# A change to a kernel

A Trainium2 kernel in raw Bass. Each change is traced through the code before it is run; then its result is given, and at the end why.

## The inputs

From the reference program:

~~~python
kernel_name = 'mk_conv_attn_hybrid_d2_conv_nhwc256_8cb289'
~~~

The reference program's inputs, by name, type and shape:

~~~text
x: float32 [8, 32, 32, 256]
L0_conv_conv_w: float32 [3, 3, 256, 192]
L0_conv_conv_b: float32 [192]
L0_conv_qkv_w: float32 [256, 192]
L0_conv_qkv_b: float32 [192]
L0_conv_attn_w: float32 [64, 64]
L0_conv_attn_b: float32 [64]
L0_conv_key_rel_w: float32 [63, 8]
L0_conv_key_rel_h: float32 [63, 8]
L1_attn_W_q: float32 [256, 128]
L1_attn_W_k: float32 [256, 128]
L1_attn_W_v: float32 [256, 128]
L1_attn_W_o: float32 [128, 256]
L1_attn_b_o: float32 [256]
L1_ffn_Wr: float32 [256, 8]
L1_ffn_br: float32 [8]
L1_ffn_W1: float32 [8, 256, 512]
L1_ffn_b1: float32 [8, 512]
L1_ffn_W2: float32 [8, 512, 256]
L1_ffn_b2: float32 [8, 256]
L1_ffn_gamma: float32 [256]
L1_ffn_beta: float32 [256]
~~~

## The kernel

This version passes the check below. Parts that the changes do not touch are left out, as marked.

~~~python
import concourse.bass as bass
from concourse import mybir
from contextlib import ExitStack
f32 = mybir.dt.float32
f32r = mybir.dt.float32r
ALU = mybir.AluOpType
ACT = mybir.ActivationFunctionType
AX = mybir.AxisListType
P = 128
B, H, W, C = 8, 32, 32, 256
TOK = H * W
TT = TOK // P
KC = C // P
# ... lines 14 to 18 left out
HALF = TOK // 2
# ... lines 20 to 24 left out
E, F, TOPK = 8, 512, 2
FC = F // P
FIRST = B // 2
def bits(ap):
    return ap.bitcast(f32)
# ... lines 30 to 43 left out
def convolutions(nc, x, conv_w, conv_b, qkv_w, qkv_b, rel_w, rel_h, q_all, bd_hi, bd_lo, hl, rel_stored, mixT_d, kq_d, rel_d, va_d):
    with ExitStack() as ctx:
        sb = lambda name, shape, dt=f32: ctx.enter_context(nc.sbuf_tensor(name, shape, dt))
        sem = lambda name: ctx.enter_context(nc.semaphore(name))
        ident = sb("c_ident", [P, P])
# ... lines 49 to 64 left out
        own = sb("c_own", [P, 2, GROUPS, HG])
# ... lines 66 to 84 left out
        vT = sb("c_vT", [P, TOK])
# ... lines 86 to 88 left out
        w_loaded, w_split, consts = sem("c_w_loaded"), sem("c_w_split"), sem("c_consts")
# ... lines 90 to 108 left out
        before = lambda b: FIRST * len(UNITS) + (b - FIRST) * len(UNITS_REL) if later(b) else b * len(UNITS)
# ... lines 110 to 118 left out
        def rel_bank(u):
            return acc[u][:].rearrange("p (i b n) -> p i b n", i=4, b=FIRST)
# ... lines 121 to 130 stand in the diff
            def _(sp):
                def load(p):
# ... lines 133 to 152 left out
                def image(b, ahead):
# ... lines 154 to 163 left out
                    sp.dma_start(mixT_d[b, 1, 0:CONV_OUT - P], cst[0:CONV_OUT - P, 1, :]).then_inc(cst_stored, 16)
# ... lines 165 to 168 left out
                    if later(b):
                        sp.wait_ge(unit_read[bank(b, "rel", RU - 1)], read(b, "rel", RU - 1))
# ... lines 171 to 179 stand in the diff
                sp.wait_ge(va_stored, 16 * GROUPS * (B + 1))
            @block.gpsimd
            def _(pool):
# ... lines 183 to 462 left out
def attention(nc, q_all, bd_hi, bd_lo, shared, first_stored, kq_d, rel_d, va_d, att_d, w1, w2, w_d):
# ... lines 464 to 468 left out
    with ExitStack() as ctx:
        sb = lambda name, shape, dt=f32: ctx.enter_context(nc.sbuf_tensor(name, shape, dt))
        sem = lambda name: ctx.enter_context(nc.semaphore(name))
        ident = sb("a_ident", [P, P])
# ... lines 473 to 476 left out
        nmax = sb("a_nmax", [P, HG, TT])
        mrow = sb("a_mrow", [2 * TT, HG // 2, P], f32r)
        sm = [ctx.enter_context(nc.psum_tensor(f"a_sm{i}", [P, TOK], f32)) for i in range(2)]
        made = sem("a_made")
        built = [sem(f"a_built{i}") for i in range(BUFS)]
        loaded = [sem(f"a_loaded{i}") for i in range(BUFS)]
# ... lines 483 to 597 left out
            def _(sp):
                load_queries(sp, 0, 0)
                sp.wait_ge(built[0], 1)
                load_keys(sp, 0, 0)
                sp.wait_ge(first_stored, 32 * len(RELS))
                load_queries(sp, 1, 1)
                sp.wait_ge(built[1], 1)
                load_keys(sp, 1, 1)
                for r, (wh, g) in enumerate(RELS):
                    sp.wait_ge(rel_lo, RU * (r + 1))
                    for part in range(2):
                        sp.dma_start(rel_d[FIRST:B, g, wh, part].rearrange("b p n -> p b n"), bits(hl[r % 2][:, part])).then_inc(rel_stored[r], 16)
                maxima(sp, 0, 0, True)
                for stored in rel_stored:
                    sp.wait_ge(stored, 32)
            @block.gpsimd
            def _(pool):
                nc.gpsimd.memset(ones_hot[:], 0.0)
                pool.drain()
                xs, ys = [[0, H // 2], [-1, W]], [[-1, H // 2], [0, W]]
                for base, pattern in ((ROW_W[0], xs), (ROW_W[1], xs), (ROW_H[0], ys), (ROW_H[1], ys), (ROW_M, [[0, HALF]])):
                    nc.gpsimd.affine_select(out=ones_hot[:], in_=ones_hot[:], compare_op=ALU.not_equal, fill=1.0, base=-base,
                                            pattern=pattern, channel_multiplier=1)
                    pool.drain()
                nc.gpsimd.sem_inc(made, 1)
                make_identity(nc, pool, ident[:], made)
                for n in range(2):
                    double_queries(pool, n, n)
            @block.scalar
            def _(act):
                for r, (wh, g) in enumerate(RELS):
                    if r == 1:
                        act.wait_ge(made, 1)
                        for h in range(HG):
                            last = nc.scalar.activation(kf[1][:, h].rearrange("p (a n) -> p a n", a=2), both_halves, ACT.Copy)
                        last.then_inc(built[1], 1)
                        act.wait_ge(first_stored, 32 * len(RELS))
                    elif r:
                        act.wait_ge(rel_stored[r - 2], 32)
                    for n in range(RU):
                        act.wait_ge(rel_done, r * RU + n + 1)
                        nc.scalar.activation(rel_target(hl[r % 2][:, 0], wh, n), rel_ps[n % BANKS][:], ACT.Copy).then_inc(rel_hi, 1)
            @block.vector
            def _(dve):
                dve.wait_ge(made, 1)
                for h in range(HG):
                    last = nc.vector.tensor_copy(kf[0][:, h].rearrange("p (a n) -> p a n", a=2), both_halves)
                last.then_inc(built[0], 1)
                for what, i, n in order:
                    if what == "rel":
                        dve.wait_ge(rel_hi, i * RU + n + 1)
                        wh = RELS[i][0]
                        nc.vector.tensor_tensor(rel_target(hl[i % 2][:, 1], wh, n), rel_ps[n % BANKS][:],
                                                rel_target(bits(hl[i % 2][:, 0]), wh, n), ALU.subtract).then_inc(rel_lo, 1)
                    elif what == "logits":
                        logits_max(dve, 0, n, 0, n)
                    else:
                        first_pass_maxima(dve, 0, True, i)
# ... lines 656 to 684 left out
        probs = bits(shared[:])
# ... lines 686 to 688 left out
        with nc.Block() as block:
# ... lines 690 to 705 left out
                def period(n, j, more, ahead):
                    if ahead:
                        load(n + 2, (j + 2) % BUFS)
                    if not (isinstance(n, int) and n == 0):
                        store(n - 1)
                    if more:
                        maxima(sp, n + 1, (j + 1) % BUFS, ahead)
# ... lines 713 to 762 left out
                def period(n, j, more, ahead):
                    for u in range(NS):
                        t, h, half = u // (2 * HG), u // 2 % HG, u % 2
                        act.wait_ge(st_done, n * NS + u + 1)
                        if h == half == 0:
                            act.wait_ge(pv_done, n * 2 * TT + 2 * t + 2)
                        nc.scalar.activation(probs[:, t % 2, h, half * HALF:(half + 1) * HALF], st[half][:], ACT.Exp
                                             ).then_inc(exp_done, 1)
                        if u in (3, 7) and not (isinstance(n, int) and n == 0):
                            copy_out(n - 1, u // 4)
# ... lines 773 to 776 left out
            def _(dve):
                def period(n, j, more, ahead):
                    if more:
                        first_pass_maxima(dve, n + 1, ahead)
                all_groups(dve, period)
            @block.tensor
            def _(pe):
# ... lines 784 to 818 left out
                pe.sem_inc(exp_done, 2)
                pe.sem_inc(pv_done, 4)
                pe.sem_inc(out_ready, 2)
# ... lines 822 to 828 stand in the diff
        sem = lambda name: ctx.enter_context(nc.semaphore(name))
        QT = TT // 2
        ident = sb("b_ident", [P, P])
# ... lines 832 to 852 left out
        vT32 = sb("b_vT32", [P, HALF])
        v_sb = [sb(f"b_v{s}", [P, TT, U]) for s in range(2)]
        nmax, ssum, rsum = sb("b_nmax", [P, TT]), sb("b_ssum", [P, TT]), sb("b_rsum", [P, TT])
# ... lines 856 to 867 stand in the diff
        sums_loaded = [sem(f"b_sums_loaded{i}") for i in range(2)]
        sums_inv, sums_stored = sem("b_sums_inv"), sem("b_sums_stored")
# ... lines 870 to 877 left out
        s_done, max_ready, exp_done = sem("b_s_done"), sem("b_max_s"), sem("b_exp_done")
# ... lines 879 to 886 stand in the diff
        HI_STEPS = B_STEPS[2:]
# ... lines 888 to 909 left out
        def period(b, s, before, after):
            steps = []
            for i in range(TT):
                steps.append(("scores", i, b, s))
                steps += [(what, k, b + d, s if d == 0 else 1 - s) for what, k, d in BETWEEN[i]
                          if d == 0 or (d == 1 and after) or (d == -1 and before)]
            return steps
# ... lines 917 to 926 stand in the diff
        pair = lambda t: slice(2 * t, 2 * t + 2)
# ... lines 928 to 930 left out
        with nc.Block() as block:
            @block.sync
            def _(sp):
# ... lines 934 to 953 left out
                def load_x(n, s, j, wait=True):
# ... lines 955 to 957 left out
                    sp.dma_start(xb[s][:, j * QT:(j + 1) * QT, :], x_v[n, :, j * QT:(j + 1) * QT, :]).then_inc(x_loaded[j], 16)
                def store_t(n, j):
                    sp.wait_ge(c_read, n * NCS + c_at("out", 2 * j + 1) + 2)
                    sp.nop(nofuse=True)
                    sp.dma_start(t_v[n, :, j * QT:(j + 1) * QT, :], t_sb[j][:]).then_inc(t_stored[j], 16)
                def store_v(n, j):
# ... lines 964 to 971 stand in the diff
                        if after:
# ... lines 973 to 998 left out
                    load_sums(b)
# ... lines 1000 to 1006 stand in the diff
                    sp.wait_ge(x_loaded[j], 16)
                    load_x(1, 1, j, False)
                sp.wait_ge(sums_stored, 32)
                for j in range(2):
# ... lines 1011 to 1029 stand in the diff
                nc.gpsimd.memset(wp[:], 0.0).then_inc(consts, 1)
                make_identity(nc, pool, ident[:], consts)
                def run(steps):
                    for what, k, n, s in steps:
                        if what == "var":
                            pool.wait_ge(var_ready, n * 2 + k + 1)
                            nc.gpsimd.tensor_tensor(rstd[:, k], var[:, k], power[:], ALU.pow).then_inc(rstd_ready, 1)
                        if what == "vvar":
                            pool.wait_ge(vart_ready, n * 2 + k + 1)
                            nc.gpsimd.tensor_tensor(rstdt[:, k], vart[:, k], power[:], ALU.pow).then_inc(rstdt_ready, 1)
                all_images(pool, run)
            @block.scalar
            def _(act):
                def run(steps):
                    for what, k, n, s in steps:
# ... lines 1045 to 1067 left out
                        elif what == "grow":
                            j, i = k // QT, k % QT
                            nc.scalar.activation(xb[s][:, k, :], xb[s][:, k, :], ACT.Identity, bias=shift[s][:, j, i:i + 1],
                                                 scale=grow[s][:, j, i:i + 1]).then_inc(grown_ready, 1)
# ... lines 1072 to 1079 left out
                        elif what == "v":
                            act.wait_ge(a_done, n * NA + a_at("v", k) + 1)
                            nc.scalar.activation(vT32[:], a_ps[:], ACT.Copy).then_inc(a_read, 1)
                        elif what == "vt":
                            act.wait_ge(a_done, n * NA + a_at("vt", k) + 1)
                            nc.scalar.activation(v_sb[s][:, k * QT:(k + 1) * QT, :], a_ps[:].rearrange("p (t u) -> p t u", u=U),
                                                 ACT.Copy).then_inc(a_read, 1)
                        elif what == "turn":
# ... lines 1088 to 1098 stand in the diff
                    for h in range(HG):
                        act.dma_start(wp[32 * h:32 * h + DH, g], attn_w[(g * HG + h) * DH:(g * HG + h + 1) * DH]).then_inc(proj_loaded, 16)
                act.dma_start(pb[DK:P], attn_b.rearrange("(p a) -> p a", a=1)).then_inc(proj_loaded, 16)
                for i, w in enumerate((w_q, w_k, w_v)):
                    act.dma_start(w_st[:, :, i], w.rearrange("(k p) u -> p k u", p=P)).then_inc(w_loaded, 16)
                act.dma_start(wo[:], w_o).then_inc(w_loaded, 16)
                act.dma_start(bo[:], b_o.rearrange("(a c) -> a c", a=1).to_broadcast([P, C])).then_inc(w_loaded, 16)
# ... lines 1106 to 1109 left out
            def _(dve):
                def spread(buf, st, m, v, ready):
# ... lines 1112 to 1120 left out
                def run(steps):
                    for what, k, n, s in steps:
# ... lines 1123 to 1165 left out
                        elif what == "out":
# ... lines 1167 to 1170 left out
                            for t in range(2 * k, 2 * k + 2):
                                last = nc.vector.scalar_tensor_tensor(t_sb[k // 2][:, t % QT, :], by_tile(c_ps[:])[:, t % 2, :], rsum[:, t:t + 1],
# ... lines 1173 to 1182 left out
            def _(pe):
# ... lines 1184 to 1263 left out
                pe.sem_inc(exp_done, 1)
                pe.sem_inc(pT_ready, 1)
                pe.sem_inc(o_read, 1)
                pe.sem_inc(a_read, 1)
                pe.sem_inc(b_read, 1)
                pe.sem_inc(c_read, 1)
# ... lines 1270 to 1350 stand in the diff
        sem = lambda name: ctx.enter_context(nc.semaphore(name))
        HT = TT // 2
        UNITS = 2 * TOPK * FC
        LATE = 3
        HB = 4
        GB = 4
# ... lines 1357 to 1367 stand in the diff
        v_lo = [sb(f"x_v_lo{s}", [P, KC, TOK], f32r) for s in range(2)]
        t_sb = sb("x_t", [P, HT, C])
        hid = [sb(f"x_hid{i}", [P, HALF]) for i in range(GB)]
        h_hi = [sb(f"x_h_hi{i}", [P, HALF], f32r) for i in range(HB)]
        h_lo = [sb(f"x_h_lo{i}", [P, HALF], f32r) for i in range(HB)]
        z = sb("x_z", [P, KC, HALF])
        zt = sb("x_zt", [P, HT, C])
        st6, mv = sb("x_st6", [P, HT, 6]), sb("x_mv", [P, HT, 2])
        var, rstd, shift = sb("x_var", [P, HT]), sb("x_rstd", [P, HT]), sb("x_shift", [P, HT])
# ... lines 1377 to 1383 stand in the diff
        h_done, hid_ready, hhi_ready, h_split, y_done = (sem(f"x_{n}") for n in ("h_done", "hid_s", "hhi_s", "h_split", "y_done"))
        z_ready, turned, power_ready = sem("x_z_s"), sem("x_turned"), sem("x_power_s")
        var_ready, rstd_ready, shift_ready, normed_ready, out_ready, out_stored = (
            sem(f"x_{n}") for n in ("var_s", "rstd_s", "shift_s", "normed_s", "out_s", "out_stored"))
        def period(b, s, before, after):
# ... lines 1389 to 1402 left out
                    steps.append(("split", k - UNITS + 4, b + 1, 1 - s))
            return steps
# ... lines 1405 to 1421 stand in the diff
                out_v = out.rearrange("b h w c -> b (h w) c").rearrange("b (t p) c -> b p t c", p=P)
                t_v = t_d.rearrange("b (t p) c -> b p t c", p=P)
# ... lines 1424 to 1458 stand in the diff
                    sp.nop(nofuse=True)
                    sp.dma_start(out_v[n, :, j * HT:(j + 1) * HT, :], t_sb[:]).then_inc(out_stored, 16)
                def image(b, s, before, after):
                    if after:
                        load_experts(b + 1, 1 - s)
                    if before:
                        store(b - 1, 1)
# ... lines 1466 to 1481 stand in the diff
                def run(steps):
                    for what, k, n, s in steps:
                        if what == "shift":
                            pool.wait_ge(var_ready, n * 2 + k + 1)
                            nc.gpsimd.tensor_tensor(rstd[:], var[:], power[:], ALU.pow).then_inc(rstd_ready, 1)
                nc.gpsimd.memset(power[:], -0.5)
                make_identity(nc, pool, ident[:], consts)
                all_images(pool, run)
            @block.scalar
            def _(act):
                def run(steps):
                    for what, k, n, s in steps:
                        if what == "split":
                            act.wait_ge(v_loaded, n * 16 + 16)
                            if not (isinstance(n, int) and n == 0):
                                act.wait_ge(y_done, n * UNITS - UNITS + HB)
                            nc.scalar.activation(v_hi[s][:, k], vT[s][:, k], ACT.Copy).then_inc(vhi_ready, 1)
                        if what == "hidden":
                            j, e, f = unit(k)
                            act.wait_ge(h_done, n * UNITS + k + 1)
# ... lines 1502 to 1518 stand in the diff
                row = lambda r: r[:].rearrange("p (a c) -> p a c", a=1).to_broadcast([P, HT, C])
                def run(steps):
                    for what, k, n, s in steps:
# ... lines 1522 to 1536 stand in the diff
                            dve.wait_ge(turned, n * 2 + k)
                            for c in range(KC):
                                last = nc.vector.scalar_tensor_tensor(z[:, c, :], y_ps[k][c][:], b2w[s][:, c:c + 1], vT[s][:, c, half(k)],
                                                                      ALU.add, ALU.add)
# ... lines 1541 to 1553 left out
                        if what == "norm":
                            dve.wait_ge(rows_loaded, 32)
                            dve.wait_ge(t_loaded, n * 32 + k * 16 + 16)
                            nc.vector.tensor_tensor(t_sb[:], t_sb[:], row(bet), ALU.add)
                        if what == "final":
                            dve.wait_ge(normed_ready, n * 2 + k + 1)
# ... lines 1560 to 1565 stand in the diff
                def run(steps):
                    for what, k, n, s in steps:
# ... lines 1568 to 1581 left out
                        if what == "expert":
# ... lines 1583 to 1588 left out
                            first, last = e + f == 0, e == TOPK - 1 and f == FC - 1
# ... lines 1590 to 1594 left out
                        if what == "turn":
                            pe.wait_ge(z_ready, n * 2 + k + 3)
                            pe.wait_ge(normed_ready, n * 2 + k)
                            for i in range(HT):
                                for c in range(KC):
                                    m = nc.tensor.transpose(by_tile(i)[:, tile(c)], z[:, c, tile(i)], ident[:])
                            m.then_inc(turned, 1)
                pe.sem_inc(hid_ready, 2)
                pe.sem_inc(h_split, GB)
# ... lines 1604 to 1610 stand in the diff
    _operands["conv"] = operands
def attention_phase(nc, *operands):
    _operands["attention"] = operands
def self_attention_phase(nc, *operands):
    _operands["self_attention"] = operands
def router_phase(nc, *operands):
    _operands["router"] = operands
def expert_phase(nc, w1, b1, w2, b2, gamma, beta, t_d, vT_d, wts_d, idx_d, out):
    x, conv_w, conv_b, qkv_w, qkv_b, rel_w, rel_h = _operands["conv"][:7]
# ... lines 1620 to 1625 stand in the diff
          nc.sbuf_tensor("p_bd_lo", [P, 2, GROUPS, REL * HG], f32r) as bd_lo,
# ... lines 1627 to 1635 stand in the diff
def build(nc, a, out):
    def scratch(name, shape, dt=f32):
        return nc.dram_tensor(name, shape, dt, kind="Internal").ap()
    mixT_d = scratch("mixT_d", (B, KC, P, TOK))
# ... lines 1640 to 1642 left out
    att_d = scratch("att_d", (B, GROUPS, P, TOK))
    rsum_d = scratch("rsum_d", (B, GROUPS, HG, TOK))
    t_d = scratch("t_d", (B, TOK, C))
    vT_d = scratch("vT_d", (B, KC, P, TOK))
    vsum_d = scratch("vsum_d", (B, P, KC, TT // 2))
    wts_d, idx_d = scratch("wts_d", (B, TOPK)), scratch("idx_d", (B, TOPK), mybir.dt.uint32)
    with (nc.sbuf_tensor("shared", [P, 2, FIRST, TOK], f32r) as shared,
          nc.sbuf_tensor("q_all", [P, B, TOK], f32r) as q_all,
          nc.sbuf_tensor("bd_hi", [P, 2, GROUPS, REL * HG], f32r) as bd_hi,
          nc.sbuf_tensor("bd_lo", [P, 2, GROUPS, REL * HG], f32r) as bd_lo,
          nc.semaphore("rel_first_stored") as first_stored):
# ... lines 1654 to 1674 left out
~~~

## The check

Each version is built for the chip and then run in the instruction-level simulator with its race detector on. The run must end, and the outputs must be finite and agree with the reference within bounds. A version can fail by a data race, a semaphore race, a deadlock, NaN or inf, wrong values, a read of memory that it has not written, or a refusal by the build. The simulator fills memory that was never written with NaN and refuses most reads of bytes that still belong to an earlier tile. The race detector takes semaphore waits and drains, with what follows from them, as order. Queue order serves between TensorE's matmuls and transposes, except in the row-tile case below; on another engine it does not order a compute instruction's write after an earlier compute instruction's read, whatever the distance. It also counts as data races, when nothing orders them, two engines on one PSUM bank and 32-partition quadrant, reads included; two matmuls from different row tiles of one tiling mode into one bank and quadrant; and two Pool instructions in which different Q7 cores both read or both write the same 16 partitions, the cores being counted from each operand's start partition. A wait on an engine's compute instruction covers its earlier compute instructions. Most reads of SBUF or PSUM bytes last written under another tensor's name are refused, padding included.

## Change 1, to the kernel above

~~~diff
--- before.py
+++ after.py
@@ -121,10 +121,7 @@
         def image_rows(ap):
             return ap.rearrange("p (y x) -> p y x", x=W)
         def all_images(eng, image):
-            with eng.Fori(0, FIRST, 2) as b:
-                image(b, 0, True)
-                image(b + 1, 1, True)
-            for b in range(FIRST, B):
+            for b in range(B):
                 image(b, b % 2, b + 1 < B)
         with nc.Block() as block:
             @block.sync
@@ -171,9 +168,7 @@
                         wh, g = (b - FIRST) % 2, (b - FIRST) // 2
                         for part in range(2):
                             sp.dma_start(rel_d[0:FIRST, g, wh, part].rearrange("b p n -> p b n"), bits(hl[:, part])).then_inc(rel_stored, 16)
-                with sp.Fori(0, FIRST) as b:
-                    image(b, True)
-                for b in range(FIRST, B):
+                for b in range(B):
                     image(b, b + 2 < B)
                 sp.wait_ge(kq_stored, KQ_DMAS * 16 * (B + 1))
                 sp.wait_ge(cst_stored, 32 * (B + 1))
@@ -822,7 +817,8 @@
                 all_groups(pe, period)
                 for half in range(2):
                     weighted(NG - 1, (NG - 1) % BUFS, TT - 1, half)
-def self_attention(nc, x, attn_w, attn_b, w_q, w_k, w_v, w_o, b_o, mixT_d, att_d, rsum_d, t_d, vT_d, vsum_d):
+def self_attention(nc, x, attn_w, attn_b, w_q, w_k, w_v, w_o, b_o, mixT_d, att_d, rsum_d, t_d, vT_d,
+                   w_r, b_r, b1, b2, bias_d, t_sb, v2T, vsum, wr, br, t_stored, vT_stored, router_loaded, bias_stored):
     with ExitStack() as ctx:
         sb = lambda name, shape, dt=f32: ctx.enter_context(nc.sbuf_tensor(name, shape, dt))
         ps = lambda name, n: ctx.enter_context(nc.psum_tensor(name, [P, n], f32))
@@ -856,12 +852,9 @@
         probs = [sb(f"b_probs{i}", [P, TOK]) for i in range(2)]
         pT = [sb(f"b_pT{i}", [P, TT, 2 * P]) for i in range(2)]
         oT = [sb(f"b_oT{i}", [P, 2 * P]) for i in range(2)]
-        t_sb = [sb(f"b_t{j}", [P, QT, C]) for j in range(2)]
         st6t, mvt = sb("b_st6t", [P, QT, 6]), sb("b_mvt", [P, QT, 2])
         vart, rstdt = (sb(f"b_{n}", [P, 2, QT]) for n in ("vart", "rstdt"))
         v2 = sb("b_v2", [P, QT, C])
-        v2T = sb("b_v2T", [P, KC, HALF])
-        vsum = sb("b_vsum", [P, KC, TT // 2])
         s_ps, pT_ps, o_ps = ps("b_s_ps", TOK), ps("b_pT_ps", TOK), ps("b_o_ps", 2 * P)
         a_ps, b_ps, c_ps = ps("b_a_ps", 2 * C), ps("b_b_ps", HALF), ps("b_c_ps", 2 * C)
         consts, proj_loaded, w_loaded, w_split = sem("b_consts"), sem("b_proj_loaded"), sem("b_w_loaded"), sem("b_w_split")
@@ -879,8 +872,6 @@
         pT_done, pT_ready = sem("b_pT_done"), sem("b_pT_s")
         o_done, o_read = sem("b_o_done"), sem("b_o_read")
         vart_ready, rstdt_ready, v_ready = (sem(f"b_{n}_s") for n in ("vart", "rstdt", "v"))
-        t_stored = [sem(f"b_t_stored{j}") for j in range(2)]
-        vT_stored, vsum_stored = sem("b_vT_stored"), sem("b_vsum_stored")
         A_STEPS = [("mix", 0), ("mix", 1), ("mix", 2), ("mix", 3), ("ut", 0), ("ut", 1), ("v", 0), ("vt", 0),
                    ("ut", 2), ("ut", 3), ("v", 1), ("vt", 1)]
         B_STEPS = [("proj", 0), ("proj", 1), ("q", 0), ("k", 0), ("q", 1), ("k", 1)]
@@ -917,10 +908,8 @@
         def all_images(eng, run):
             run([(what, k, 0, 0) for what, k in FRONT])
             run(period(0, 0, False, True))
-            with eng.Fori(1, B - 1, 2) as b:
-                run(period(b, 1, True, True))
-                run(period(b + 1, 0, True, True))
-            run(period(B - 1, 1, True, False))
+            for b in range(1, B):
+                run(period(b, b % 2, True, b + 1 < B))
             run([(what, k, B - 1, 1) for slot in BETWEEN for what, k, d in slot if d == -1])
         half = lambda j: slice(j * HALF, (j + 1) * HALF)
         tile = lambda t: slice(t * P, (t + 1) * P)
@@ -964,8 +953,6 @@
                     sp.wait_ge(c_read, n * NCS + c_at("turn", 2 * j + 1) + 2)
                     sp.nop(nofuse=True)
                     sp.dma_start(vT_v[n, :, :, half(j)], v2T[:]).then_inc(vT_stored, 16)
-                    if j == 1:
-                        sp.dma_start(vsum_d[n], vsum[:]).then_inc(vsum_stored, 16)
                 def image(b, s, before, after, ahead):
                     if before:
                         store_v(b - 1, 0)
@@ -1000,7 +987,6 @@
                 for stored in t_stored:
                     sp.sem_inc(stored, 16)
                 sp.sem_inc(vT_stored, 16)
-                sp.sem_inc(vsum_stored, 16)
                 sp.wait_ge(sums_inv, 2)
                 sp.dma_start(rsum_d[1:B].rearrange("b g h (j c) -> (g h j) b c", j=16), rs[:, 1:B]).then_inc(sums_stored, 16)
                 for j in range(2):
@@ -1011,19 +997,18 @@
                     load_att(1, j)
                 load_mix(1)
                 image(0, 0, False, True, True)
-                with sp.Fori(1, B - 3, 2) as b:
-                    image(b, 1, True, True, True)
-                    image(b + 1, 0, True, True, True)
-                image(B - 3, 1, True, True, True)
-                image(B - 2, 0, True, True, False)
+                sp.dma_start(wr[:], w_r.rearrange("(c p) e -> p c e", p=P)).then_inc(router_loaded, 16)
+                sp.dma_start(br[:], b_r.rearrange("(a e) -> a e", a=1).to_broadcast([B, E])).then_inc(router_loaded, 16)
+                with nc.allow_non_contiguous_dma(reason="biases of all experts, turned once"):
+                    for e in range(E):
+                        sp.dma_start(bias_d[e, :, 0:FC], b1[e].rearrange("(c p) -> p c", p=P)).then_inc(bias_stored, 16)
+                        sp.dma_start(bias_d[e, :, FC:FC + KC], b2[e].rearrange("(c p) -> p c", p=P)).then_inc(bias_stored, 16)
+                for b in range(1, B - 1):
+                    image(b, b % 2, True, True, b + 2 < B)
                 image(B - 1, 1, True, False, False)
                 store_v(B - 1, 0)
                 store_t(B - 1, 1)
                 store_v(B - 1, 1)
-                for stored in t_stored:
-                    sp.wait_ge(stored, 16 * (B + 1))
-                sp.wait_ge(vT_stored, 16 * (2 * B + 1))
-                sp.wait_ge(vsum_stored, 16 * (B + 1))
             @block.gpsimd
             def _(pool):
                 nc.gpsimd.memset(power[:], -0.5)
@@ -1088,11 +1073,9 @@
                             act.wait_ge(c_done, n * NCS + c_at("turn", k) + 1)
                             if k % 2 == 0:
                                 act.wait_ge(vT_stored, n * 32 + 16 * (k // 2) + 16)
-                            if k == 0:
-                                act.wait_ge(vsum_stored, n * 16 + 16)
                             for c in range(KC):
                                 last = nc.scalar.activation(v2T[:, c, cols(k % 2)], by_chunk(c_ps[:])[:, c], ACT.Copy,
-                                                            accum_out=vsum[:, c, k:k + 1])
+                                                            accum_out=vsum[:, n, c, k:k + 1])
                             last.then_inc(c_read, 1)
                 act.wait_ge(consts, 2)
                 for g in range(GROUPS):
@@ -1270,81 +1253,8 @@
                 pe.wait_ge(consts, 2)
                 pe.wait_ge(proj_loaded, 16 * (NH + 1))
                 all_images(pe, run)
-def router(nc, w_r, b_r, vsum_d, wts_d, idx_d):
+def experts(nc, gamma, beta, t_d, vT_d, w_d, bias_d, vsum, wr, br, t_stored, vT_stored, router_loaded, bias_stored, out):
     CAPACITY = float(-(-B * TOK * 5 // (4 * E)))
-    with ExitStack() as ctx:
-        sb = lambda name, shape, dt=f32: ctx.enter_context(nc.sbuf_tensor(name, shape, dt))
-        sem = lambda name: ctx.enter_context(nc.semaphore(name))
-        parts = sb("r2_parts", [P, B, KC, TT // 2])
-        vm = sb("r2_vm", [P, KC, B])
-        wr = sb("r2_wr", [P, KC, E])
-        br = sb("r2_br", [B, E])
-        ones = sb("r2_ones", [B, B])
-        lg, rw, scale = sb("r2_lg", [B, E]), sb("r2_rw", [B, E]), sb("r2_scale", [B, E])
-        nmax, total = sb("r2_nmax", [B, 1]), sb("r2_total", [B, 1])
-        best, idx = sb("r2_best", [B, 8]), sb("r2_idx", [B, 8], mybir.dt.uint32)
-        wts = sb("r2_wts", [B, TOPK])
-        logits = ctx.enter_context(nc.psum_tensor("r2_logits", [B, E], f32))
-        loads = ctx.enter_context(nc.psum_tensor("r2_loads", [B, E], f32))
-        loaded, made, vm_ready, logits_done = sem("r2_loaded"), sem("r2_made"), sem("r2_vm_s"), sem("r2_logits_done")
-        max_ready, exp_ready, rw_ready, loads_done = sem("r2_max_s"), sem("r2_exp_s"), sem("r2_rw_s"), sem("r2_loads_done")
-        chosen, stored = sem("r2_chosen"), sem("r2_stored")
-        with nc.Block() as block:
-            @block.sync
-            def _(sp):
-                sp.dma_start(parts[:].rearrange("p b c f -> p b (c f)"), vsum_d.rearrange("b p c f -> p b (c f)")).then_inc(loaded, 16)
-                sp.dma_start(wr[:], w_r.rearrange("(c p) e -> p c e", p=P)).then_inc(loaded, 16)
-                sp.dma_start(br[:], b_r.rearrange("(a e) -> a e", a=1).to_broadcast([B, E])).then_inc(loaded, 16)
-                sp.wait_ge(chosen, 1)
-                sp.dma_start(wts_d, wts[:]).then_inc(stored, 16)
-                sp.dma_start(idx_d, idx[:, 0:TOPK]).then_inc(stored, 16)
-                sp.wait_ge(stored, 32)
-            @block.scalar
-            def _(act):
-                for i, (out, in_) in enumerate(((rw, lg), (rw, lg), (wts, best[:, 0:TOPK]))):
-                    act.wait_ge(max_ready, i + 1)
-                    nc.scalar.activation(out[:], in_ if i == 2 else in_[:], ACT.Exp, bias=nmax[:], accum_out=total[:]
-                                         ).then_inc(exp_ready, 1)
-            @block.vector
-            def _(dve):
-                def softmax(out, in_, i):
-                    nc.vector.tensor_reduce(nmax[:], in_, axis=AX.X, op=ALU.max, negate=True).then_inc(max_ready, 1)
-                    dve.wait_ge(exp_ready, i + 1)
-                    nc.vector.reciprocal(total[:], total[:])
-                    dve.drain()
-                    return nc.vector.tensor_scalar(out, out, total[:], None, ALU.mult)
-                nc.vector.memset(ones[:], 1.0).then_inc(made, 1)
-                dve.wait_ge(loaded, 48)
-                nc.vector.tensor_reduce(vm[:].rearrange("p c b -> p b c"), parts[:], axis=AX.X, op=ALU.add).then_inc(vm_ready, 1)
-                dve.wait_ge(logits_done, 1)
-                nc.vector.scalar_tensor_tensor(lg[:], logits[:], 1.0 / TOK, br[:], ALU.mult, ALU.add)
-                dve.drain()
-                softmax(rw[:], lg[:], 0).then_inc(rw_ready, 1)
-                dve.wait_ge(loads_done, 1)
-                nc.vector.tensor_scalar(scale[:], loads[:], float(TOK), None, ALU.mult)
-                dve.drain()
-                nc.vector.reciprocal(scale[:], scale[:])
-                dve.drain()
-                nc.vector.tensor_scalar(scale[:], scale[:], CAPACITY, 1.0, ALU.mult, ALU.min)
-                dve.drain()
-                nc.vector.tensor_tensor(lg[:], rw[:], scale[:], ALU.mult)
-                dve.drain()
-                softmax(rw[:], lg[:], 1)
-                dve.drain()
-                nc.vector.max(best[:], rw[:])
-                dve.drain()
-                nc.vector.max_index(idx[:], best[:], rw[:])
-                softmax(wts[:], best[:, 0:TOPK], 2).then_inc(chosen, 1)
-            @block.tensor
-            def _(pe):
-                pe.wait_ge(vm_ready, 1)
-                for c in range(KC):
-                    m = nc.tensor.matmul(logits[:], vm[:, c, :], wr[:, c, :], start=c == 0, stop=c == KC - 1)
-                m.then_inc(logits_done, 1)
-                pe.wait_ge(made, 1)
-                pe.wait_ge(rw_ready, 1)
-                nc.tensor.matmul(loads[:], ones[:], rw[:], start=True, stop=True).then_inc(loads_done, 1)
-def experts(nc, b1, b2, gamma, beta, t_d, vT_d, wts_d, idx_d, w_d, out):
     with ExitStack() as ctx:
         sb = lambda name, shape, dt=f32: ctx.enter_context(nc.sbuf_tensor(name, shape, dt))
         ps = lambda name, n: ctx.enter_context(nc.psum_tensor(name, [P, n], f32))
@@ -1357,11 +1267,15 @@
         ident = sb("x_ident", [P, P])
         gam, bet = sb("x_gam", [P, C]), sb("x_bet", [P, C])
         power = sb("x_power", [P, HT])
-        idx = sb("x_idx", [1, TOPK], mybir.dt.uint32)
+        vm = sb("x_vm", [P, KC, B])
+        ones = sb("x_ones", [B, P])
+        lg, rw, scale = sb("x_lg", [B, E]), sb("x_rw", [B, E]), sb("x_scale", [B, E])
+        nmax, total = sb("x_nmax", [B, 1]), sb("x_total", [B, 1])
+        best, idx = sb("x_best", [B, 8]), sb("x_idx", [B, 8], mybir.dt.uint32)
+        wrow, diag = sb("x_wrow", [B, TOPK]), sb("x_diag", [B, B, TOPK])
+        wts = sb("x_wts", [P, B, TOPK])
         w = [sb(f"x_w{s}", [P, TOPK, 4, 2, F], f32r) for s in range(2)]
-        b1_sb = [sb(f"x_b1{s}", [P, TOPK, FC]) for s in range(2)]
-        b2_sb = [sb(f"x_b2{s}", [P, TOPK, KC]) for s in range(2)]
-        wts = [sb(f"x_wts{s}", [P, TOPK]) for s in range(2)]
+        bias = [sb(f"x_bias{s}", [P, TOPK, FC + KC]) for s in range(2)]
         b2w = [sb(f"x_b2w{s}", [P, KC]) for s in range(2)]
         vT = [sb(f"x_vT{s}", [P, KC, TOK]) for s in range(2)]
         v_hi = [sb(f"x_v_hi{s}", [P, KC, TOK], f32r) for s in range(2)]
@@ -1377,7 +1291,11 @@
         h_ps = [ps(f"x_h_ps{i}", HALF) for i in range(2)]
         y_ps = [[ps(f"x_y_ps{j}{c}", HALF) for c in range(KC)] for j in range(2)]
         z_ps = [ps(f"x_z_ps{i}", 2 * C) for i in range(2)]
-        consts, idx_loaded, small_loaded, v_loaded = (sem(f"x_{n}") for n in ("consts", "idx_l", "small_l", "v_l"))
+        logits, loads, spread = z_ps[0][0:B, 0:E], z_ps[0][0:B, C:C + E], z_ps[1][:, 0:B * TOPK]
+        vm_ready, logits_done, max_ready, exp_ready = (sem(f"x_{n}") for n in ("vm_s", "logits_done", "max_s", "exp_s"))
+        rw_ready, loads_done, chosen, diag_ready, spread_done = (sem(f"x_{n}") for n in ("rw_s", "loads_done", "chosen", "diag_s", "spread_done"))
+        wts_ready = sem("x_wts_s")
+        consts, small_loaded, v_loaded = (sem(f"x_{n}") for n in ("consts", "small_l", "v_l"))
         w_loaded = [[sem(f"x_w_loaded{s}{i}") for i in range(2 * TOPK)] for s in range(2)]
         rows_loaded, t_loaded = sem("x_rows_l"), sem("x_t_l")
         vhi_ready, v_split = sem("x_vhi_s"), sem("x_v_split")
@@ -1405,17 +1323,15 @@
         def all_images(eng, run):
             run([("split", c, 0, 0) for c in range(KC)])
             run(period(0, 0, False, True))
-            with eng.Fori(1, B - 1, 2) as b:
-                run(period(b, 1, True, True))
-                run(period(b + 1, 0, True, True))
-            run(period(B - 1, 1, True, False))
+            for b in range(1, B):
+                run(period(b, b % 2, True, b + 1 < B))
             run([("expert", UNITS - LATE + k, B - 1, 1) for k in range(LATE)])
             run([(what, 1, B - 1, 1) for what in ("sum", "turn", "stats", "shift", "norm", "final")])
         half = lambda j: slice(j * HALF, (j + 1) * HALF)
         tile = lambda t: slice(t * P, (t + 1) * P)
         unit = lambda k: (k // (UNITS // 2), k // FC % TOPK, k % FC)
         by_tile = lambda i: z_ps[i // 2][:, i % 2 * C:(i % 2 + 1) * C]
-        SMALL = 16 * (2 * TOPK + 1)
+        SMALL = 16 * TOPK
         with nc.Block() as block:
             @block.sync
             def _(sp):
@@ -1424,35 +1340,26 @@
                 def load_tokens(n, s, first=False):
                     if not first:
                         sp.wait_ge(z_ready, n * 2)
-                        sp.nop(nofuse=True)
+                    if n == B - 1:
+                        sp.wait_ge(vT_stored, 16 * (2 * B + 1))
                     sp.dma_start(vT[s][:], vT_d[n].rearrange("c p n -> p c n")).then_inc(v_loaded, 16)
-                    sp.dma_start(wts[s][:], wts_d[n].rearrange("(a k) -> a k", a=1).to_broadcast([P, TOPK])).then_inc(small_loaded, 16)
                 def load_experts(n, s, first=False):
-                    sp.dma_start(idx[:], idx_d[n].rearrange("(a k) -> a k", a=1)).then_inc(idx_loaded, 16)
-                    if first:
-                        load_tokens(n, s, first)
-                    sp.wait_ge(idx_loaded, n * 16 + 16)
-                    sp.nop(nofuse=True)
-                    chosen = [sp.value_load(idx[0:1, k:k + 1], min_val=0, max_val=E - 1) for k in range(TOPK)]
+                    chosen_here = [sp.value_load(idx[n:n + 1, k:k + 1], min_val=0, max_val=E - 1) for k in range(TOPK)]
                     if not first:
                         sp.wait_ge(y_done, n * UNITS - UNITS + HB)
-                        sp.nop(nofuse=True)
-                    for k, e in enumerate(chosen):
+                    for k, e in enumerate(chosen_here):
                         for second in range(2):
                             sp.dma_start(bits(w[s][:, k, 2 * second:2 * second + 2]), w_d[e, :, 2 * second:2 * second + 2]
                                          ).then_inc(w_loaded[s][2 * k + second], 16)
+                            if second == 0:
+                                sp.dma_start(bias[s][:, k], bias_d[e]).then_inc(small_loaded, 16)
                     if not first:
-                        sp.wait_ge(small_loaded, n * SMALL)
-                        sp.nop(nofuse=True)
                         load_tokens(n, s)
-                    with nc.allow_non_contiguous_dma(reason="biases of an expert, a word per partition"):
-                        for k, e in enumerate(chosen):
-                            sp.dma_start(b1_sb[s][:, k], b1[e].rearrange("(c p) -> p c", p=P)).then_inc(small_loaded, 16)
-                            sp.dma_start(b2_sb[s][:, k], b2[e].rearrange("(c p) -> p c", p=P)).then_inc(small_loaded, 16)
                 def load_t(n, j, first=False):
                     if not first:
                         sp.wait_ge(out_stored, n * 32 + j * 16)
-                        sp.nop(nofuse=True)
+                    if n == B - 1:
+                        sp.wait_ge(t_stored[j], 16 * (B + 1))
                     sp.dma_start(t_sb[:], t_v[n, :, j * HT:(j + 1) * HT, :]).then_inc(t_loaded, 16)
                 def store(n, j):
                     sp.wait_ge(out_ready, n * 2 + j + 2)
@@ -1466,16 +1373,20 @@
                         load_t(b, 0)
                     store(b, 0)
                     load_t(b, 1)
+                load_tokens(0, 0, first=True)
+                sp.wait_ge(bias_stored, 16 * 2 * E)
+                sp.wait_ge(chosen, 1)
                 load_experts(0, 0, first=True)
                 load_t(0, 0, first=True)
                 sp.dma_start(gam[:], gamma.rearrange("(a c) -> a c", a=1).to_broadcast([P, C])).then_inc(rows_loaded, 16)
                 sp.dma_start(bet[:], beta.rearrange("(a c) -> a c", a=1).to_broadcast([P, C])).then_inc(rows_loaded, 16)
                 image(0, 0, False, True)
-                with sp.Fori(1, B - 2, 2) as b:
-                    image(b, 1, True, True)
-                    image(b + 1, 0, True, True)
-                image(B - 1, 1, True, False)
+                for b in range(1, B):
+                    image(b, b % 2, True, b + 1 < B)
                 store(B - 1, 1)
+                for stored in t_stored:
+                    sp.wait_ge(stored, 16 * (B + 1))
+                sp.wait_ge(vT_stored, 16 * (2 * B + 1))
                 sp.wait_ge(out_stored, 32 * B)
             @block.gpsimd
             def _(pool):
@@ -1502,17 +1413,23 @@
                             act.wait_ge(h_split, n * UNITS + k + 1)
                             if k == 0:
                                 act.wait_ge(small_loaded, n * SMALL + SMALL)
-                            nc.scalar.activation(hid[k % GB][:], h_ps[k % 2][:], ACT.Gelu, bias=b1_sb[s][:, e, f:f + 1]
+                            if k == n == 0:
+                                act.wait_ge(wts_ready, 1)
+                            nc.scalar.activation(hid[k % GB][:], h_ps[k % 2][:], ACT.Gelu, bias=bias[s][:, e, f:f + 1]
                                                  ).then_inc(hid_ready, 1)
                             act.drain()
                             act.wait_ge(y_done, n * UNITS + k + 1)
-                            nc.scalar.activation(h_hi[k % HB][:], hid[k % GB][:], ACT.Copy, scale=wts[s][:, e:e + 1]).then_inc(hhi_ready, 1)
+                            nc.scalar.activation(h_hi[k % HB][:], hid[k % GB][:], ACT.Copy, scale=wts[:, n, e:e + 1]).then_inc(hhi_ready, 1)
                         if what == "norm":
                             act.wait_ge(shift_ready, n * 2 + k + 1)
                             act.wait_ge(out_ready, n * 2 + k + 1)
                             for i in range(HT):
                                 last = nc.scalar.activation(zt[:, i, :], by_tile(i), ACT.Identity, bias=shift[:, i:i + 1], scale=rstd[:, i:i + 1])
                             last.then_inc(normed_ready, 1)
+                for i, (probs, in_) in enumerate(((rw, lg[:]), (rw, lg[:]), (wrow, best[:, 0:TOPK]))):
+                    act.wait_ge(max_ready, i + 1)
+                    nc.scalar.activation(probs[:], in_, ACT.Exp, bias=nmax[:], accum_out=total[:]).then_inc(exp_ready, 1)
+                nc.scalar.preload_act_table_set("gelu_and_others")
                 all_images(act, run)
             @block.vector
             def _(dve):
@@ -1522,15 +1439,15 @@
                         if what == "split":
                             dve.wait_ge(vhi_ready, n * KC + k + 1)
                             nc.vector.tensor_tensor(v_lo[s][:, k], vT[s][:, k], bits(v_hi[s][:, k]), ALU.subtract).then_inc(v_split, 1)
-                            if k == 0:
+                            if k == KC - 1:
                                 dve.wait_ge(small_loaded, n * SMALL + SMALL)
-                                nc.vector.tensor_scalar(b2w[s][:], b2_sb[s][:, 0], wts[s][:, 0:1], None, ALU.mult)
+                                nc.vector.tensor_scalar(b2w[s][:], bias[s][:, 0, FC:FC + KC], wts[:, n, 0:1], None, ALU.mult)
                                 dve.drain()
-                                nc.vector.scalar_tensor_tensor(b2w[s][:], b2_sb[s][:, 1], wts[s][:, 1:2], b2w[s][:], ALU.mult, ALU.add)
+                                nc.vector.scalar_tensor_tensor(b2w[s][:], bias[s][:, 1, FC:FC + KC], wts[:, n, 1:2], b2w[s][:], ALU.mult, ALU.add)
                         if what == "hidden":
                             j, e, f = unit(k)
                             dve.wait_ge(hhi_ready, n * UNITS + k + 1)
-                            nc.vector.scalar_tensor_tensor(h_lo[k % HB][:], hid[k % GB][:], wts[s][:, e:e + 1], bits(h_hi[k % HB][:]),
+                            nc.vector.scalar_tensor_tensor(h_lo[k % HB][:], hid[k % GB][:], wts[:, n, e:e + 1], bits(h_hi[k % HB][:]),
                                                            ALU.mult, ALU.subtract).then_inc(h_split, 1)
                         if what == "sum":
                             dve.wait_ge(y_done, n * UNITS + (k + 1) * (UNITS // 2) + HB)
@@ -1560,6 +1477,41 @@
                             nc.vector.tensor_tensor(zt[:], zt[:], row(gam), ALU.mult)
                             dve.drain()
                             nc.vector.tensor_tensor(t_sb[:], t_sb[:], zt[:], ALU.add).then_inc(out_ready, 1)
+                def softmax(probs, in_, i):
+                    nc.vector.tensor_reduce(nmax[:], in_, axis=AX.X, op=ALU.max, negate=True).then_inc(max_ready, 1)
+                    dve.wait_ge(exp_ready, i + 1)
+                    nc.vector.reciprocal(total[:], total[:])
+                    dve.drain()
+                    return nc.vector.tensor_scalar(probs, probs, total[:], None, ALU.mult)
+                nc.vector.tensor_reduce(vm[:].rearrange("p c b -> p b c"), vsum[:], axis=AX.X, op=ALU.add).then_inc(vm_ready, 1)
+                nc.vector.memset(ones[:], 1.0)
+                dve.wait_ge(logits_done, 1)
+                nc.vector.scalar_tensor_tensor(lg[:], logits, 1.0 / TOK, br[:], ALU.mult, ALU.add)
+                dve.drain()
+                softmax(rw[:], lg[:], 0).then_inc(rw_ready, 1)
+                dve.wait_ge(loads_done, 1)
+                nc.vector.tensor_scalar(scale[:], loads, float(TOK), None, ALU.mult)
+                dve.drain()
+                nc.vector.reciprocal(scale[:], scale[:])
+                dve.drain()
+                nc.vector.tensor_scalar(scale[:], scale[:], CAPACITY, 1.0, ALU.mult, ALU.min)
+                dve.drain()
+                nc.vector.tensor_tensor(lg[:], rw[:], scale[:], ALU.mult)
+                dve.drain()
+                softmax(rw[:], lg[:], 1)
+                dve.drain()
+                nc.vector.max(best[:], rw[:])
+                dve.drain()
+                nc.vector.max_index(idx[:], best[:], rw[:]).then_inc(chosen, 1)
+                softmax(wrow[:], best[:, 0:TOPK], 2)
+                dve.wait_ge(consts, 1)
+                dve.drain()
+                own = ident[0:B, 0:B].rearrange("b (c a) -> b c a", a=1).to_broadcast([B, B, TOPK])
+                nc.vector.tensor_tensor(diag[:], wrow[:].rearrange("b (a k) -> b a k", a=1).to_broadcast([B, B, TOPK]), own, ALU.mult
+                                        ).then_inc(diag_ready, 1)
+                dve.wait_ge(spread_done, 1)
+                nc.vector.tensor_copy(wts[:].rearrange("p b k -> p (b k)"), spread).then_inc(wts_ready, 1)
+                dve.drain()
                 all_images(dve, run)
             @block.tensor
             def _(pe):
@@ -1604,7 +1556,16 @@
                 pe.sem_inc(y_done, HB)
                 pe.sem_inc(z_ready, 2)
                 pe.sem_inc(out_ready, 1)
+                pe.wait_ge(router_loaded, 32)
+                pe.wait_ge(vm_ready, 1)
+                for c in range(KC):
+                    m = nc.tensor.matmul(logits, vm[:, c, :], wr[:, c, :], start=c == 0, stop=c == KC - 1)
+                m.then_inc(logits_done, 1)
+                pe.wait_ge(rw_ready, 1)
+                nc.tensor.matmul(loads, ones[:, 0:B], rw[:], start=True, stop=True).then_inc(loads_done, 1)
                 pe.wait_ge(consts, 1)
+                pe.wait_ge(diag_ready, 1)
+                nc.tensor.matmul(spread, ones[:], diag[:].rearrange("b c k -> b (c k)"), start=True, stop=True).then_inc(spread_done, 1)
                 all_images(pe, run)
 _operands = {}
 def conv_phase(nc, *operands):
@@ -1620,6 +1581,9 @@
     mixT_d, kq_d, rel_d, va_d = _operands["conv"][12:]
     att_d = _operands["attention"][8]
     w_d = nc.dram_tensor("w_d", (E, P, 4, 2, F), f32, kind="Internal").ap()
+    bias_d = nc.dram_tensor("bias_d", (E, P, FC + KC), f32, kind="Internal").ap()
+    w_r, b_r = _operands["router"][:2]
+    HT = TT // 2
     with (nc.sbuf_tensor("p_shared", [P, 2, FIRST, TOK], f32r) as shared,
           nc.sbuf_tensor("p_q_all", [P, B, TOK], f32r) as q_all,
           nc.sbuf_tensor("p_bd_hi", [P, 2, GROUPS, REL * HG], f32r) as bd_hi,
@@ -1627,9 +1591,17 @@
           nc.semaphore("p_first_stored") as first_stored):
         convolutions(nc, x, conv_w, conv_b, qkv_w, qkv_b, rel_w, rel_h, q_all, bd_hi, bd_lo, shared, first_stored, mixT_d, kq_d, rel_d, va_d)
         attention(nc, q_all, bd_hi, bd_lo, shared, first_stored, kq_d, rel_d, va_d, att_d, w1, w2, w_d)
-    self_attention(nc, *_operands["self_attention"])
-    router(nc, *_operands["router"])
-    experts(nc, b1, b2, gamma, beta, t_d, vT_d, wts_d, idx_d, w_d, out)
+    with (nc.sbuf_tensor("p_t0", [P, HT, C], f32) as t0, nc.sbuf_tensor("p_t1", [P, HT, C], f32) as t1,
+          nc.sbuf_tensor("p_v2T", [P, KC, HALF], f32) as v2T,
+          nc.sbuf_tensor("p_vsum", [P, B, KC, TT // 2], f32) as vsum,
+          nc.sbuf_tensor("p_wr", [P, KC, E], f32) as wr, nc.sbuf_tensor("p_br", [B, E], f32) as br,
+          nc.semaphore("p_t_stored0") as t_stored0, nc.semaphore("p_t_stored1") as t_stored1,
+          nc.semaphore("p_vT_stored") as vT_stored, nc.semaphore("p_router_loaded") as router_loaded,
+          nc.semaphore("p_bias_stored") as bias_stored):
+        t_stored = [t_stored0, t_stored1]
+        self_attention(nc, *_operands["self_attention"][:-1], w_r, b_r, b1, b2, bias_d, [t0, t1], v2T, vsum, wr, br,
+                       t_stored, vT_stored, router_loaded, bias_stored)
+        experts(nc, gamma, beta, t_d, vT_d, w_d, bias_d, vsum, wr, br, t_stored, vT_stored, router_loaded, bias_stored, out)
 _INS = ["x"] + ["L0_conv_" + n for n in ("conv_w", "conv_b", "qkv_w", "qkv_b", "attn_w", "attn_b", "key_rel_w", "key_rel_h")] + \
     ["L1_attn_" + n for n in ("W_q", "W_k", "W_v", "W_o", "b_o")] + \
     ["L1_ffn_" + n for n in ("Wr", "br", "W1", "b1", "W2", "b2", "gamma", "beta")]
~~~

### Trace

1. Hunks in order.
 - Convolutions: both `Fori` loops become Python loops.
 - `self_attention`: new operands; `t_sb`, `v2T`, `vsum`, `t_stored` and `vT_stored` come from the caller; the `vsum_d` store, `vsum_stored` and the end waits go; loops are unrolled; SP loads `wr`, `br` and fills `bias_d`; `accum_out` goes to `vsum[:, n, c, k:k+1]`.
 - `router` is deleted. `experts` gets its tensors, with `logits`, `loads` in `z_ps[0]` and `spread` in `z_ps[1]`.
 - `experts` SP: no `idx_d` or `wts_d` loads, `SMALL = 16 * TOPK`, several waits gone, end waits added. ACT, DVE and PE get the router code. `expert_phase` allocates the shared tensors.

2. Unrolled loops. Convolutions: b = 0..3 gave parities 0,1,0,1 and True; `b % 2, b + 1 < B` gives the same. SP: `b + 2 < B` is True for 0..5, False for 6, 7. The definition of `later` is left out, so its value for an integer b below 4 is not judged. `self_attention` SP: the old loop was b = 1..4, then 5 True, 6 False; the new one gives b + 2 < 8 True through 5. Periods 1..7 keep s = 1,0,...,1, and the last has `after` False. The counts match.

3. Call arguments. `_operands["self_attention"][:-1]` drops `vsum_d`; the 14 that follow, `w_r, b_r, b1, b2, bias_d, [t0, t1], v2T, vsum, wr, br`, and four semaphore arguments, match the signature. The `experts` call matches too.

4. Are stores still in flight when the block ends without waits? ACT's `turn` waits `vT_stored >= n*32 + 16*(k//2) + 16`. At n = 7, k = 2 that is 256 = 16 + 15 stores. Only store (7,1) can be pending, and it reads `p_v2T`, which outlives the block. `load_tokens(7)` waits 16*17 = 272 = 16 + 16*16. For `t_d`, `load_t(7, j)` waits 144 = 16 + 8*16. DVE's guard on `t_stored` for earlier images is in left-out lines. The final SP waits repeat both values.

5. `vsum`. ACT writes n = 0..7, c = 0..1, k = 0..3, all 64 words; DVE reduces them in the next block into `vm` viewed as [P, B, KC]. Each word has one writer, so the lost `vsum_stored` wait guarded nothing that remains.

6. `wr`, `br`, `bias_d`. PE waits `router_loaded` 32, the sum of both DMAs, before `logits`; DVE reads `br` after `logits_done`, which follows. `bias_d` has 2*8 DMAs, waited in full as 256 by SP before `load_experts`. Columns 0:4 and 4:6 fill the six words per partition. Each DMA moves 512 words, far under the descriptor limit.

7. Router chain. DVE reduces to `nmax`, `max_ready` 1, ACT writes `rw` and `total`, `exp_ready` 1, DVE reciprocal, drain, scale, `rw_ready`. PE uses `ones`, set earlier on DVE. Before ACT rewrites `rw` on `max_ready` 2, DVE has waited `loads_done`, so PE's read is over. `nmax` is rewritten only after `exp_ready` i. The DVE read of `total` in one softmax precedes the next `max_ready`. `max_index` increments `chosen`; `idx` is never rewritten. All closed.

8. PSUM sharing. `logits` and `loads` lie in one bank at columns 0 and 256. Does the second start harm the first? DVE has read `logits` before `rw_ready`, and the Trainium skill's PSUM page says clearing touches bits, not data. DVE's read of `loads` is before `diag_ready`. `spread` is copied by DVE before its first `sum`; PE's `turn` at n = 0, k = 0 needs `z_ready` 3, two of which are PE's own, the third coming after that copy. No shared bank is touched by two engines at once.

9. `spread` values: ones[8,128] transposed times diag[8,16] gives wrow[c,k] on every partition. `ident` is guarded by `consts` 1 on both DVE and PE. DVE drains after writing `wts`; ACT waits `wts_ready` 1 at n = k = 0, before its first use as scale.

10. Is deadlock possible? SP waits `chosen`, which needs DVE, ACT and PE, and those need only `wr`/`br`, already issued. PE's `spread` needs Pool's identity, independent of SP. No cycle.

11. `small_loaded`. Each image gives two DMAs, 32. The removed line `sp.wait_ge(small_loaded, n * SMALL)` used to separate images. Now, for n = 1, `y_done >= 16 - 16 + 4` is met by PE's own `sem_inc(y_done, HB)`, so image 1's bias DMAs can be issued while image 0's are in flight, and the readers wait for 32. On the chip this is unsafe: the Trainium skill's DMA page says two DMAs in flight on one semaphore can fill the count early.

12. Does the check see it so? `v_loaded` in the passing code bears on this: `load_tokens(1)` waits `z_ready` 2, met by PE, and no wait names `v_loaded` of image 0; the wait on `small_loaded`, fed by DMAs issued later on that SP queue, comes between. That order exists only if a wait on a queue's later DMA covers its earlier ones, and then increments of one queue are themselves ordered. Under that reading, 32 is met by image 0's pair. The point is not proved, and it remains the chief risk; `v_loaded` now has the same exposure.

13. Buffer reuse. `bias[s]` for image n is overwritten after `y_done >= 16(n-1) + 4`, so all units of n-2 are done, and with them ACT's bias reads and DVE's `b2w` reads, which precede `h_split`. `vT[s]` waits `z_ready >= 2n`, both sums of n-2. `b2w` moving to k == KC - 1 stays before `hidden` and has its drain.

14. Legality and space. `value_load` reads `idx[n:n+1]` at partition n after `chosen`; 16 loads instead of 8 on SP, register limits not shown. Space in `experts`: roughly 151 KiB plus 12.4 KiB shared, under 208 KiB. PSUM stays at 8 banks.

15. Weighing. Data order, counts and shapes close. The riskiest new access is the bias read under `small_loaded`; what would close it is same-queue order, as the passing `v_loaded` implies. If the check refuses that, the failure is a semaphore race. The forecast is a narrow pass.

Verdict before the run: it passes the check (chance of passing: 57 in 100).

### Result

The version failed with a semaphore race.

~~~text
SemaphoreRace: SP (I-18425) increments semaphore 226:x_v_l from 16 to 32 and is not ordered after Activation (I-18867)'s wait for it >= 16, which can be met by SP (I-18321) (incremented it to 16) and also by this update: on hardware the wait may pass after either.
~~~

## Trying a fix

Step 12 found it: `v_loaded` (226:x_v_l) is raised from 16 to 32 by `load_tokens(1)` while Activation's wait for 16 can still be open. SP must wait for `n * 16` first; `small_loaded`, step 11, needs `n * SMALL` before its first bias DMA.

~~~diff
--- before.py
+++ after.py
@@ -1341,4 +1341,5 @@
                     if not first:
                         sp.wait_ge(z_ready, n * 2)
+                        sp.wait_ge(v_loaded, n * 16)
                     if n == B - 1:
                         sp.wait_ge(vT_stored, 16 * (2 * B + 1))
@@ -1348,4 +1349,5 @@
                     if not first:
                         sp.wait_ge(y_done, n * UNITS - UNITS + HB)
+                        sp.wait_ge(small_loaded, n * SMALL)
                     for k, e in enumerate(chosen_here):
                         for second in range(2):
~~~

Each new wait counts every earlier increment of its semaphore, so image n's increments follow those that the readers of image n - 1 count. Both waits are met by DMAs already issued on SP, so no cycle arises. `w_loaded` is closed through `y_done`, and `t_loaded` through `out_stored`. No memory is added. The remaining risk is another fault that the first one hid, such as one in the left-out waits of the unrolled phases. Chance of passing: 82 in 100.

The patched version passed the check.

The run confirms that both waits together pass the check, though not on a chip. The patch cures the `v_loaded` race by waiting for full counts; no run tested the `small_loaded` hunk alone. It keeps consecutive images' token loads apart, as the passing kernel did through its `small_loaded` wait. Unlike that kernel, it also holds image n's weight DMAs, which did not need it, behind image n - 1's biases. The forecast's `w_loaded` claim rests on left-out PE lines.

## Why change 1 failed

The race detector's rule for a wait for at least a count: an increment that the wait did not count is safe when ordered after that wait, or after the increments that it counted, and races only when ordered after neither. The patched version supplies the second.

Before the change, SP waited for `small_loaded` >= 80 between the two token loads. The DMAs it counted include ones issued after image 0's token load; that this served as order is inferred from the passing kernel.

On a chip, the Trainium skill's DMA page says two DMAs in flight on one semaphore can fill the count early.

The trace in hindsight. Step 12 went wrong. It saw that `v_loaded` had "the same exposure" and that the `small_loaded` wait lay between the two token loads. It then reasoned that if a wait on a later DMA covers earlier ones, "increments of one queue are themselves ordered". That does not follow. Such cover needs a wait, and the change had deleted the wait; the DMA page says completion is not FIFO per issuing engine.

Step 11 had already shown the deletion, the guard met by PE's own increment, and the skill page's warning, for `small_loaded`. Step 12 applied the same arithmetic to `z_ready` 2, "met by PE", and so had the reported pair in hand; only its reading of queue order set it aside. Step 15 then rested on order "as the passing `v_loaded` implies", although the passing kernel held that wait.

The `small_loaded` race of step 11 is likely real. The message does not name it, and the patched version closes it with a wait of its own, so no run shows it separately. Step 13's buffer reuse stands. Step 6 has a slip that decides nothing: only the `b1` DMAs move 512 words, and each `b2` DMA moves 256.

To carry over. When a change deletes a wait between two DMAs that increment one semaphore, recheck every semaphore that wait covered, including ones it does not name, and discount remaining guards that a start-up `sem_inc` already meets for the first images.
